# A change to a kernel

A Trainium2 kernel in raw Bass. Each change is traced through the code before it is run; then its result is given, and at the end why.

## The inputs

From the reference program:

~~~python
kernel_name = 'mk_sandwich_d1_jaxref_r4_2120cc'
_drawn_inputs = setup_inputs
def setup_inputs(seed: int=0):
    np.random.seed(seed)
    _w = jnp.asarray
    def _L0_attn_setup():
        import jax, jax.numpy as jnp
        import numpy as np
        DIM = 512
        HIDDEN = 1024
        BATCH = 4
        SEQ = 512
        key = jax.random.key(seed)
        ks = jax.random.split(key, 4)
        scale_in = 1.0 / np.sqrt(DIM)
        scale_out = 1.0 / np.sqrt(HIDDEN)
        return {'x': jax.random.normal(ks[0], (BATCH, SEQ, DIM), dtype=jnp.float32), 'W_in': jax.random.normal(ks[1], (HIDDEN, DIM), dtype=jnp.float32) * scale_in, 'b_in': jnp.zeros((HIDDEN,), dtype=jnp.float32), 'W_out': jax.random.normal(ks[2], (DIM, HIDDEN), dtype=jnp.float32) * scale_out, 'b_out': jnp.zeros((DIM,), dtype=jnp.float32), 'gamma': jnp.ones((HIDDEN,), dtype=jnp.float32), 'beta': jnp.zeros((HIDDEN,), dtype=jnp.float32)}
    _L0_attn_in = _L0_attn_setup()
    def _L0_ffn_setup():
        import jax, jax.numpy as jnp
        import numpy as np
        B, S, H, I = (1, 64, 512, 1536)
        def _quantized_matmul(x, w, scale):
            wq = w.astype(jnp.float8_e4m3fn).astype(x.dtype)
            y = jnp.einsum('bsi,io->bso', x, wq)
            return y * scale
        key = jax.random.key(seed)
        ks = jax.random.split(key, 7)
        return {'x': jax.random.normal(ks[0], (B, S, H), dtype=jnp.float32), 'gate_w': jax.random.normal(ks[1], (H, I), dtype=jnp.float32) * 0.02, 'up_w': jax.random.normal(ks[2], (H, I), dtype=jnp.float32) * 0.02, 'down_w': jax.random.normal(ks[3], (I, H), dtype=jnp.float32) * 0.02, 'gate_scale': jax.random.uniform(ks[4], (I,), dtype=jnp.float32, minval=0.5, maxval=1.5), 'up_scale': jax.random.uniform(ks[5], (I,), dtype=jnp.float32, minval=0.5, maxval=1.5), 'down_scale': jax.random.uniform(ks[6], (H,), dtype=jnp.float32, minval=0.5, maxval=1.5)}
    _L0_ffn_in = _L0_ffn_setup()
    _d = {'L0_attn_x': _L0_attn_in['x'], 'L0_attn_W_in': _L0_attn_in['W_in'], 'L0_attn_b_in': _L0_attn_in['b_in'], 'L0_attn_W_out': _L0_attn_in['W_out'], 'L0_attn_b_out': _L0_attn_in['b_out'], 'L0_attn_gamma': _L0_attn_in['gamma'], 'L0_attn_beta': _L0_attn_in['beta'], 'L0_ffn_gate_w': _L0_ffn_in['gate_w'], 'L0_ffn_up_w': _L0_ffn_in['up_w'], 'L0_ffn_down_w': _L0_ffn_in['down_w'], 'L0_ffn_gate_scale': _L0_ffn_in['gate_scale'], 'L0_ffn_up_scale': _L0_ffn_in['up_scale'], 'L0_ffn_down_scale': _L0_ffn_in['down_scale']}
    _x0 = _d['L0_attn_x']
    _d['L0_attn_x'] = jax.random.normal(jax.random.fold_in(jax.random.key(seed), 1), (2, 1024, 512), dtype=_x0.dtype)
    del _x0
    return _d
def setup_inputs(seed=0):
    import zlib
    import numpy as np
    out = dict(_drawn_inputs(seed))
    spreads = {'L0_attn_b_in': (0.0, 0.1),
     'L0_attn_b_out': (0.0, 0.1),
     'L0_attn_gamma': (1.0, 0.2),
     'L0_attn_beta': (0.0, 0.1)}
    factors = {}
    for name, (base, spread) in spreads.items():
        noise = np.random.default_rng([zlib.crc32(name.encode()), seed]).standard_normal(out[name].shape)
        drawn = base * np.exp(spread * noise) if base else spread * noise
        out[name] = jnp.asarray(drawn.astype(out[name].dtype))
    for name, factor in factors.items():
        out[name] = (out[name] * factor).astype(out[name].dtype)
    return out
~~~

## The kernel

This version passes the check below. Parts that the changes do not touch are left out, as marked.

~~~python
from contextlib import ExitStack
from dataclasses import dataclass, field
import concourse.bass as bass
from concourse import mybir
P = 128
F32 = mybir.dt.float32
F32R = mybir.dt.float32r
I32 = mybir.dt.int32
ALU = mybir.AluOpType
ACT = mybir.ActivationFunctionType
AX_X = mybir.AxisListType.X
LN_EPS = 1e-5
# ... lines 13 to 41 left out
class Timetable:
    def __init__(self, last_step):
        self.jobs = {}
        self.last_step = last_step
        self.tensor_before = None
    def add(self, engine, name, steps, after, rank, two_ports=False, no_ports=False):
        self.jobs[name] = Job(engine, steps, list(after), rank, two_ports, no_ports)
    def tensor(self, name, steps, after, rank=0.0):
        after = list(after)
        if self.tensor_before is not None:
            after.append((self.tensor_before, 0.0))
        self.tensor_before = name
        self.add("tensor", name, steps, after, rank)
    def lay(self):
        open_jobs = {e: [] for e in ENGINE_FREE}
        for name, job in self.jobs.items():
# ... lines 58 to 66 left out
        free = dict(ENGINE_FREE)
        shared_until, pool_until = -60.0, -60.0
        tick = -600
        while len(begin) < len(self.jobs) or running:
# ... lines 71 to 79 left out
            for engine, names in open_jobs.items():
# ... lines 81 to 96 left out
                if engine == "gpsimd" and job.steps > 1 and not job.no_ports and any(
                        self.jobs[v].two_ports and self.jobs[v].ready <= now and self.jobs[v].rank < job.rank
                        for v in open_jobs["vector"]):
# ... lines 100 to 106 stand in the diff
                if engine == "vector" and job.two_ports:
# ... lines 108 to 111 left out
U_STEPS, Y_STEPS, TRANSPOSE_STEPS, GATE_UP_STEPS, DOWN_STEPS, FIRST_U_STEPS, ROUND_STEPS = 7.0, 14.0, 1.0, 3.9, 1.9, 7.4, 2.8
ROOT_STEPS, NORM_STEPS, RESIDUAL_STEPS, LOW_STEPS = 1.7, 2.8, 2.8, 1.6
SIDE_STEPS = 0.95
BEHIND_TENSOR, BEHIND_SIDE, BEHIND_POOL = 1.0, 0.3, 0.5
ISSUE_STEPS, LOAD_STEPS, LOAD_LANDS = 1.0, 1.5, 7.0
# ... lines 117 to 138 stand in the diff
    TH = T // batch
    def side(engine, name, after, rank, steps=SIDE_STEPS, two_ports=False):
        t.add(engine, name, steps, after, rank, two_ports)
    def rank(n, k):
        return 100.0 * n + k
    def pair(*name):
        return [(*name, h) for h in range(2)]
    def norm_x(n, after, k):
        for b in range(batch):
            for h in range(2):
                side("vector", ("x_half", n, b, h), after, k)
            side("vector", ("x_whole", n, b), [(v, 0.0) for v in pair("x_half", n, b)], k)
# ... lines 151 to 170 stand in the diff
        side("vector", ("y_whole", n, b), [(v, 0.0) for v in pair("y_half", n, b)], k)
        side("gpsimd", ("y_root", n, b), [(("y_whole", n, b), 0.2)], k, ROOT_STEPS)
# ... lines 173 to 179 stand in the diff
                side("vector", ("residual", n, b, h), [(("y_norm", n, b, h), 0.2)], k, two_ports=True)
# ... lines 181 to 187 left out
    def transpose_x1(n, b, after, k):
        t.tensor(("t2", n, b), TRANSPOSE_STEPS, [(v, 0.2) for v in pair("r_norm", n, b)] + after, k)
        for h in range(2):
# ... lines 191 to 209 stand in the diff
        if n < LAST:
            side("gpsimd", ("z_norm", n, b), [(("z_root", n, b), 0.0)], k, NORM_STEPS)
            done = [("z_norm", n, b)]
        else:
            for h in range(2):
                side("vector", ("z_norm", n, b, h), [(("z_root", n, b), BEHIND_POOL)], k, two_ports=True)
            done = pair("z_norm", n, b)
        if n < LAST or b < batch - 1:
            side("gpsimd", ("z_add", n, b), [(v, 0.2) for v in done], k, RESIDUAL_STEPS)
        else:
            for h in range(2):
                side("vector", ("z_add", n, b, h), [(v, 0.2) for v in done], k)
    def load(name, after, parts=1):
        t.add("sync", name, ISSUE_STEPS * parts, after, 0.0)
# ... lines 224 to 235 stand in the diff
    def weights():
        before = {}
        def behind(strand, name):
            after = [(before[strand], 0.0)] if strand in before else []
            before[strand] = name
            return after
        for i in range(NP):
# ... lines 243 to 250 left out
            if by_transfer(i):
# ... lines 252 to 257 left out
                t.add("gpsimd", ("settle", i), SETTLE_ISSUE_STEPS,
# ... lines 259 to 264 stand in the diff
                j = bank_before(i)
# ... lines 266 to 271 left out
            for h in range(2):
                side("vector", ("peak", i, h), done(i) + behind("peak", ("peak", i, h)) + [(peaks_from, 0.0)], PEAK_RANK + 0.01 * i)
# ... lines 274 to 279 stand in the diff
    for j in range(KH):
# ... lines 281 to 284 left out
        for jj in range(4):
            side("scalar", ("first_u_copy", q, jj), [(("first_u", q), BEHIND_TENSOR)], 0)
    norm_x(1, x_landed[1], -2)
    for b in range(batch):
# ... lines 289 to 295 stand in the diff
        x_landed[n] = load(("x_load", n), [(("t1", n - 1, b), X_BEHIND if n < 4 else 0.3) for b in range(batch)], parts=batch)
        norm_x(n, x_landed[n], rank(n - 1, 10) if n > 2 else X2)
# ... lines 298 to 358 stand in the diff
        down(LAST, i, rank(NB, 9))
# ... lines 360 to 366 left out
def recurrent_sandwich_kernel(nc, x, w_in_t, w_out_t, b_in, beta, gamma, b_out, gate_w, up_w, down_w,
                              gate_scale, up_scale, down_scale, identity, out):
    batch, seq, dim = x.shape
    hidden = w_in_t.shape[1]
    inner = gate_w.shape[1]
    KD = dim // P
    KH = hidden // P
    KI = inner // P
    T = 128
    NB = seq // T
    LAST = NB - 1
    CH = KH * batch
    RING = 2 * T
    TOK = batch * T
    HALF = dim // 2
    TH = T // batch
    QUADS = KH // 4
    MS = KH // 2
# ... lines 385 to 387 left out
    with ExitStack() as ctx:
        def sb(name, shape, dt=F32):
            return ctx.enter_context(nc.sbuf_tensor(name, shape, dt))
        def ps(name, shape):
            return ctx.enter_context(nc.psum_tensor(name, shape, F32))
        def sem(name):
            return ctx.enter_context(nc.semaphore(name))
        w_in_sb = sb("w_in_sb", [P, KD, hidden])
# ... lines 396 to 402 left out
        cols = sb("cols", [P, 3, KH])
# ... lines 404 to 408 left out
        pieces = []
# ... lines 410 to 417 left out
        NP = len(pieces)
# ... lines 419 to 421 left out
        x_norm_t = sb("x_norm_t", [P, KD, TOK])
        pairs = sb("pairs", [P, RING, CH, 2])
        pairs_by_batch = pairs[:, :, :, :].rearrange("p s (b j) k -> p s b j k", b=batch)
        x_res = [sb(f"x_res{i}", [P, batch, dim]) for i in range(2)]
        y = sb("y", [P, batch, dim])
# ... lines 427 to 433 stand in the diff
        fused_lo = sb("fused_lo", [P, NF, TOK], F32R)
        z = sb("z", [P, batch, dim])
        OWN = 3
        raw_own = sb("raw_own", [P, OWN, dim])
        raw = [raw_own[:, r, :] for r in range(OWN)] + [z[:, b, :] for b in range(batch)] + [
            x_res[1][:, b, :] for b in range(batch)] + [x1_norm[:, b, :] for b in range(batch)]
        EARLY_RAW, LATE_RAW, EARLY = len(raw), len(raw) - 2 * batch, GATE_UP_PIECES
        raw_of = [i % EARLY_RAW if i < EARLY else (i - EARLY) % LATE_RAW for i in range(NP)]
        raw_use = [raw_of[:i].count(raw_of[i]) for i in range(NP)]
        def raw_before(i):
            return max((j for j in range(i) if raw_of[j] == raw_of[i]), default=None)
        NR = 4
        rounders_own = sb("rounders", [P, NR, dim], F32R)
        rounders = [rounders_own[:, r, :] for r in range(NR)] + [
            x1_lo[:, b * KD // 2:(b + 1) * KD // 2, :].rearrange("p k t -> p (k t)") for b in range(batch)]
        rounder_of = [i % len(rounders) if i < EARLY else (i - EARLY) % NR for i in range(NP)]
# ... lines 450 to 455 left out
        norms = sb("norms", [P, 10, batch])
# ... lines 457 to 470 stand in the diff
            return max((j for j in bank_of if j < i and bank_of[j] == bank_of[i]), default=None)
# ... lines 472 to 474 left out
        s_w_in_in = [sem(f"s_w_in_in{m}") for m in range(MS)]
        s_w_out_in = sem("s_w_out_in")
        s_ident_in = sem("s_ident_in")
        s_raw_in = [sem(f"s_raw_in{r}") for r in range(EARLY_RAW)]
# ... lines 479 to 483 left out
        s_cleared = sem("s_cleared")
        s_bias = sem("s_bias")
# ... lines 486 to 488 left out
        s_peak = sem("s_peak")
# ... lines 490 to 495 stand in the diff
        s_blank = sem("s_blank")
# ... lines 497 to 504 left out
        s_x_norm_t = sem("s_x_norm_t")
# ... lines 506 to 513 stand in the diff
        s_x1 = sem("s_x1")
# ... lines 515 to 520 left out
        s_fused = sem("s_fused")
# ... lines 522 to 541 left out
        def z_normed(tile):
# ... lines 543 to 562 stand in the diff
            return max(i for i in range(EARLY) if raw_of[i] == r)
        def last_in_rounder(r):
            return max(i for i in range(NP) if rounder_of[i] == r)
        def last_rounded_in(bank):
            return tensor_pieces(max(i for i in bank_of if bank_of[i] == bank) + 1)
        at = timetable(NB, T, batch, KH, KI, NP, raw_before, bank_before, rounder_before, PEAKS_FROM)
# ... lines 569 to 577 left out
        def _(eng):
# ... lines 579 to 603 left out
            def load_late():
# ... lines 605 to 609 left out
                for j in range(KH):
# ... lines 611 to 617 stand in the diff
                if n >= 2:
                    eng.wait_ge(s_out_ready, batch * (n - 1))
                for b in range(batch):
                    eng.dma_start(x_res[n % 2][b:P:batch, :, :], x_blocks[n][b]).then_inc(s_x_res_in, 16)
# ... lines 622 to 640 left out
        def _(eng):
# ... lines 642 to 647 left out
            def transpose_x():
                for n in range(NB):
# ... lines 650 to 661 stand in the diff
                            ins = eng.transpose(bank[:, k * P:(k + 1) * P], x_in[:, b, k * P:(k + 1) * P],
                                                ident[:, :])
                        ins.then_inc(s_t1, 1)
            def project_first_u():
                for m in range(MS):
                    yield HEAD + FIRST["first_u"][m]
                    if m == 0:
                        eng.wait_ge(s_x_norm_t, 1)
# ... lines 670 to 677 left out
                for quad in range(QUADS):
# ... lines 679 to 681 left out
                    eng.wait_ge(s_first_u, quad + 1)
# ... lines 683 to 688 left out
                    ins.then_inc(s_u_psum, 1)
            def project_u():
# ... lines 691 to 712 stand in the diff
                for n in range(NB):
                    for b in range(batch):
                        for part in range(4):
                            yield at["y", n, b, part]
# ... lines 717 to 725 stand in the diff
                                    eng.wait_ge(s_x1_lo, batch * (LAST - 1) + b + 1)
                            for j in range(2 * part, 2 * part + 2):
                                ins = eng.matmul(wide[b][:, :],
# ... lines 729 to 731 left out
                        ins.then_inc(s_y_psum, 1)
            def transpose_x1():
                for n in range(NB):
                    for b in range(batch):
                        yield at["t2", n, b]
# ... lines 737 to 743 stand in the diff
                            eng.wait_ge(s_y_copied, 2 * (tile + 1))
                        for k in range(KD):
                            ins = eng.transpose(x1_bank(n, b)[:, k * P:(k + 1) * P], x1_norm[:, b, k * P:(k + 1) * P],
                                                ident[:, :])
                        ins.then_inc(s_t2, 1)
            def gate_up_products():
                for p in range(NB):
                    for i in range(KI):
# ... lines 752 to 754 left out
                            eng.wait_ge(s_x1_lo, batch * (p + 1))
# ... lines 756 to 767 stand in the diff
                                    ins = eng.matmul(gate_up[g][:, v, :], w_q[:, k, i * P:(i + 1) * P],
                                                     part[:, k, :], start=(k == 0 and part is x1_hi),
                                                     stop=(k == KD - 1 and part is x1_lo))
                        ins.then_inc(s_gate_up, 1)
            def down_products():
                for p in range(NB):
                    for i in range(KI):
# ... lines 775 to 781 left out
                        for b in range(batch):
# ... lines 783 to 791 left out
                            if i == KI - 1:
                                ins.then_inc(s_z_psum, 1)
                        if i < KI - 1:
                            ins.then_inc(s_down, 1)
            def round_weights():
                for i in bank_of:
# ... lines 798 to 800 left out
                        eng.wait_ge(s_signed_ident, 2)
# ... lines 802 to 809 stand in the diff
                               ).then_inc(s_rounded, 1)
# ... lines 811 to 813 left out
        def _(eng):
            def clear():
# ... lines 816 to 844 stand in the diff
            def whole_stats(w, tile):
# ... lines 846 to 1030 left out
        def _(eng):
            def warm_up():
# ... lines 1033 to 1035 left out
                eng.wait_ge(s_bias, 1)
# ... lines 1037 to 1041 left out
            def copy_x():
                for n in range(NB):
# ... lines 1044 to 1054 stand in the diff
                        ins.then_inc(s_x_norm_t, 1)
            def copy_first_u():
                parts = [(0, m, wide[m], 2) for m in range(MS)] + [(1, quad, wide[quad], 4) for quad in range(QUADS)]
                for part, (g, m, bank, columns) in enumerate(parts):
                    for jj in range(columns):
                        yield HEAD + FIRST["first_u_copy"][m] + jj if g == 0 else at["first_u_copy", m, jj]
                        j = columns * m + jj
                        if jj == 0:
                            eng.wait_ge(s_u_psum, part + 1)
# ... lines 1064 to 1067 left out
                                ACT.Identity, bias=u_bias[:, j:j + 1])
                    ins.then_inc(s_first_u, 1)
# ... lines 1070 to 1088 stand in the diff
                for t in range(NB * T):
# ... lines 1090 to 1097 stand in the diff
                        for h in range(2):
# ... lines 1099 to 1149 left out
        def _(eng):
            def prepare():
                yield HEAD
                eng.memset(minus_half[:, :], -0.5).then_inc(s_minus_half, 1)
                eng.wait_ge(s_minus_half, 1)
# ... lines 1155 to 1192 left out
            def low_parts():
                for p in range(NB):
                    for i in range(KI):
                        yield at["low", p, i]
                        f = i % NF
                        eng.wait_ge(s_fused_hi, KI * p + i + 1)
                        eng.tensor_tensor(fused_lo[:, f, :], fused[:, f, :],
                                          fused_hi[:, f, :].bitcast(F32), ALU.subtract).then_inc(s_fused_lo, 1)
            def add_constants():
                for i in range(NP):
                    if not by_transfer(i):
                        continue
                    yield at["add", i]
                    eng.wait_ge(s_raw_in[raw_of[i]], 16 * (raw_use[i] + 1))
                    eng.wait_ge(s_constant, i + 1)
                    eng.dma_start(raw[raw_of[i]], rounders[rounder_of[i]].bitcast(F32),
                                  accum_op=ALU.add).then_inc(s_summed[raw_of[i]], 16)
            def settle_weights():
                for i in range(NP):
                    if not by_transfer(i):
                        continue
                    yield at["settle", i]
# ... lines 1215 to 1221 stand in the diff
            weave(*strands)
# ... lines 1223 to 1255 left out
~~~

## The check

Each version is built for the chip and then run in the instruction-level simulator with its race detector on. The run must end, and the outputs must be finite and agree with the reference within bounds. A version can fail by a data race, a semaphore race, a deadlock, NaN or inf, wrong values, a read of memory that it has not written, or a refusal by the build. The simulator fills memory that was never written with NaN and refuses most reads of bytes that still belong to an earlier tile.

## Change 1, to the kernel above

~~~diff
--- before.py
+++ after.py
@@ -100,7 +100,10 @@
                     continue
                 names.remove(name)
                 begin[name] = now
-                free[engine] = now + job.steps
+                steps = job.steps
+                if engine not in ("vector", "scalar") and 0 <= now < self.last_step:
+                    steps *= PACE
+                free[engine] = now + steps
                 running.append((free[engine], name))
                 if engine == "gpsimd" and not job.no_ports:
                     pool_until = free[engine]
@@ -117,22 +120,39 @@
 ADD_ISSUE_STEPS, SETTLE_ISSUE_STEPS, SUM_STEPS, SUM_LANDS = 2.2, 1.9, 3.0, 6.0
 ENGINE_FREE = {"tensor": -4.0, "vector": -18.0, "scalar": -1.5, "gpsimd": -20.0, "sync": -24.0, "dma": -9.5}
 LAG = 3
+NG, NF = 2, 3
+PACE = 1.05
 DOWN_RANK, NEGATE_RANK, ISSUE_RANK, PEAK_RANK, FIRST_X1_RANK = 20.0, 0.0, -2.0, 150.0, -4.0
-Y_AT_CHUNK = (3, 10)
-LATE_Y_AT_CHUNK = {0: (4, 12), 1: (4, 11), 5: (2, 8), 6: (3, 11)}
+FIRST_Y_AT_CHUNK = 4
+BETWEEN = {
+    1: {1: "y023", 9: "y1", 11: "x0 x1", 13: "u0", 14: "u1", 15: "u2 t0 u3 t1 Y001"},
+    2: {1: "y023", 7: "y1", 9: "x0 x1", 10: "u0", 12: "u1", 14: "u2", 15: "u3 t0 t1 Y0"},
+    3: {6: "y1", 8: "x0 x1", 9: "u0", 10: "u1", 11: "u2", 14: "u3", 15: "Y001 t0 t1 Y023"},
+    4: {4: "y101", 5: "y123", 7: "x0 x1", 8: "u0", 9: "u1", 10: "u2", 11: "u3", 14: "Y001", 15: "Y023 t0 t1 Y101"},
+    5: {1: "y123", 12: "t0", 13: "t1", 14: "Y001", 15: "Y023"},
+    6: {6: "y1", 12: "t0 t1"},
+}
 GATE_UP_PIECES = 24
 TENSOR_FIRST = 16
 X2 = -1.2
 X_BEHIND = 8.0
-PEAKS_FROM = 60.0
+PEAKS_FROM = 120.0
 WARM_PRODUCTS = 4
+POOL_PIECES = (7, 11, 15, 19, 23)
+ADD_STEPS, LIFT_RANK = 2.7, 0.0
 W_OUT_FROM, W_OUT_EVERY = 8.0, 6.0
 def by_transfer(i):
     return i >= 28 or i in (9, 13, 17, 21)
+def by_pool(i):
+    return i in POOL_PIECES
+def pool_pieces(i):
+    return sum(by_pool(k) for k in range(i))
+def by_tensor(i):
+    return not by_transfer(i) and not by_pool(i)
 def transfer_pieces(i):
     return sum(by_transfer(k) for k in range(i))
 def tensor_pieces(i):
-    return i - transfer_pieces(i)
+    return sum(by_tensor(k) for k in range(i))
 def timetable(NB, T, batch, KH, KI, NP, raw_before, bank_before, rounder_before, peaks_from):
     t = Timetable(NB * T)
     LAST = NB - 1
@@ -151,20 +171,27 @@
             side("gpsimd", ("x_root", n, b), [(("x_whole", n, b), 0.2)], k, ROOT_STEPS)
             side("gpsimd", ("x_norm", n, b), [(("x_root", n, b), 0.0)], k, NORM_STEPS)
     def transpose_x(n, b, k):
-        t.tensor(("t1", n, b), TRANSPOSE_STEPS, [(("x_norm", n, b), 0.2)], k)
+        after = [(v, 0.2) for v in pair("y_copy", n - 2, b)] if n >= 4 else []
+        if n == 3:
+            after = [(("fuse", 0, KI - NG + b), 0.2)]
+        t.tensor(("t1", n, b), TRANSPOSE_STEPS, [(("x_norm", n, b), 0.2)] + after, k)
         for h in range(2):
             side("scalar", ("t1_copy", n, b, h), [(("t1", n, b), 0.5)], k)
     def project_u(n, m, k):
-            after = [((*("t1_copy", n, b), h), 0.2) for b in range(batch) for h in range(2)]
+            g = m // 2
+            after = [(v, 0.2) for v in pair("t1_copy", n, g)]
             if m >= 2:
                 after += [(("u_copy", n, m - 2, q), 0.2) for q in range(4)]
             t.tensor(("u", n, m), U_STEPS, after, k)
+            free = [((n - 2) * T + TH * (g + 1), 1.0)] if n > 1 else []
             for q in range(4):
-                side("scalar", ("u_copy", n, m, q), [(("u", n, m), BEHIND_TENSOR)], k)
-    def project_y(n, b, k):
-        for part in range(4):
+                side("scalar", ("u_copy", n, m, q), [(("u", n, m), BEHIND_TENSOR)] + free, k)
+    def project_y(n, b, k, parts=range(4)):
+        for part in parts:
             t.tensor(("y", n, b, part), Y_STEPS / 4,
                      [(T * n + TH * (b + 1), 0.5)] + (w_out_landed + rows_landed if (n, b) == (0, 0) else []), k)
+        if 3 not in parts:
+            return
         for h in range(2):
             side("vector", ("y_copy", n, b, h), [(("y", n, b, 3), BEHIND_TENSOR)], k)
             side("vector", ("y_half", n, b, h), [(("y_copy", n, b, h), 0.0)], k)
@@ -173,7 +200,8 @@
         for h in range(2):
             side("vector", ("y_norm", n, b, h), [(("y_root", n, b), BEHIND_POOL)], k, two_ports=True)
         if n < LAST or b < batch - 1:
-            side("gpsimd", ("residual", n, b), [(v, 0.2) for v in pair("y_norm", n, b)], k, RESIDUAL_STEPS)
+            side("gpsimd", ("residual", n, b),
+                 [(v, 0.2) for v in pair("y_norm", n, b)] + [(("landed", "x_res", n), LOAD_LANDS)], k, RESIDUAL_STEPS)
             summed = [("residual", n, b)] * 2
         else:
             for h in range(2):
@@ -191,19 +219,19 @@
             side("scalar", ("x1_high", n, b, h), [(("t2", n, b), 0.5)], k)
             side("vector", ("x1_low", n, b, h), [(("t2", n, b), 0.5)] + [(v, 0.4) for v in pair("x1_high", n, b)], k)
     def gate_up(p, i, after, k):
-        if KI * p + i >= 3:
-            after = after + [(("fuse", *divmod(KI * p + i - 3, KI)), 0.1)]
+        if KI * p + i >= NG:
+            after = after + [(("fuse", *divmod(KI * p + i - NG, KI)), 0.1)]
         t.tensor(("gate_up", p, i), GATE_UP_STEPS, after, k)
         side("scalar", ("gate", p, i), [(("gate_up", p, i), BEHIND_TENSOR)], k)
         side("vector", ("fuse", p, i), [(("gate", p, i), BEHIND_SIDE)], k)
-        before = [(("down", *divmod(KI * p + i - 3, KI)), 0.1)] if KI * p + i >= 3 else []
+        before = [(("down", *divmod(KI * p + i - NF, KI)), 0.1)] if KI * p + i >= NF else []
         side("scalar", ("high", p, i), [(("fuse", p, i), BEHIND_SIDE)] + before, k)
         side("gpsimd", ("low", p, i), [(("high", p, i), 0.1)], k, LOW_STEPS)
     def down(p, i, k, after=()):
         t.tensor(("down", p, i), DOWN_STEPS, [(("low", p, i), 0.1), *after], k)
-    def norm_z(n, b, after, k):
+    def norm_z(n, b, after, k, k_copy=None):
         for h in range(2):
-            side("vector", ("z_copy", n, b, h), [(after, BEHIND_TENSOR)], k)
+            side("vector", ("z_copy", n, b, h), [(after, BEHIND_TENSOR)], k if k_copy is None else k_copy)
             side("vector", ("z_half", n, b, h), [(("z_copy", n, b, h), 0.0)], k)
         side("vector", ("z_whole", n, b), [(v, 0.0) for v in pair("z_half", n, b)], k)
         side("gpsimd", ("z_root", n, b), [(("z_whole", n, b), 0.2)], k, ROOT_STEPS)
@@ -224,12 +252,18 @@
         t.add("dma", ("landed", *name), LOAD_STEPS * parts, [(name, 0.0)], 0.0)
         return [(("landed", *name), LOAD_LANDS)]
     def done(i):
+        if by_pool(i):
+            return [(("drop", i), 0.3)]
         return [(("settled", i), SUM_LANDS)] if by_transfer(i) else [(v, 0.2) for v in pair("take", i)]
     def read(i):
+        if by_pool(i):
+            return [(("drop", i), 0.3)]
         return [(("settled", i), SUM_LANDS)] if by_transfer(i) else [(("round", i), 0.3)]
     def unrounded(i):
         if by_transfer(i):
             return [(("summed", i), SUM_LANDS)] + [(v, 0.2) for v in pair("negate", i)]
+        if by_pool(i):
+            return [(("drop", i), 0.3)]
         return [(("round", i), 0.3)]
     def converted(pieces):
         return [v for i in pieces for v in done(i)]
@@ -259,6 +293,10 @@
                       [(("summed", i), SUM_LANDS)] + [(v, 0.2) for v in pair("negate", i)]
                       + behind("settle", ("settle", i)), ISSUE_RANK, no_ports=True)
                 t.add("dma", ("settled", i), SUM_STEPS, [(("settle", i), 0.0)], 0.0)
+            elif by_pool(i):
+                side("gpsimd", ("lift", i), [(("constant", i), 0.3)] + behind("lift", ("drop", i)), LIFT_RANK + 0.01 * i,
+                     ADD_STEPS)
+                side("gpsimd", ("drop", i), [(("lift", i), 0.1)], LIFT_RANK + 0.01 * i, ADD_STEPS)
             else:
                 k = -1 + 0.01 * i if i < TENSOR_FIRST else 98 + 0.01 * i
                 after = [(("constant", i), 0.2)] + behind("round", ("round", i))
@@ -274,6 +312,8 @@
         for step in range(4):
             after = [(v, 0.0) for v in pair("peak", NP - 1)] if step == 0 else [(("guard", step - 1), 0.0)]
             side("vector", ("guard", step), after + (done(NP - 1) if step == 3 else []), PEAK_RANK)
+    for n in range(2):
+        load(("x_res", n), [(T * n + 40.0, 0.0)], parts=batch)
     x_landed = {1: load(("x_load", 1), [(-18.0, 0.0)], parts=batch)}
     rows_landed = load(("rows",), [(2.0, 0.0)], parts=3)
     w_out_landed = []
@@ -289,7 +329,7 @@
         transpose_x(1, b, -1.5)
     for m in range(2):
         project_u(1, m, 3)
-    project_y(0, 0, 60)
+    project_y(0, 0, -4.5)
     for m in range(2, KH // 2):
         project_u(1, m, 3)
     def next_x(n):
@@ -298,61 +338,83 @@
     next_x(2)
     for b in range(batch):
         transpose_x(2, b, rank(1, 0))
+    project_u(2, 0, 3.5)
+    project_u(2, 1, 3.5)
     project_y(0, 1, -5)
-    project_u(2, 0, rank(1, 4))
-    project_u(2, 1, rank(1, 4))
     def split_next(p, tiles):
         for b in tiles:
             if p == 0:
-                scaled = [(("take", i, h), 0.1) for i in range(NP) if not by_transfer(i) for h in range(2)]
+                scaled = [(("take", i, h), 0.1) for i in range(NP) if by_tensor(i) for h in range(2)]
             elif p < LAST - 1:
                 scaled = [((*("z_copy", p - 1, b), h), 0.1) for h in range(2)]
             else:
                 scaled = [(("y_copy", p, b, h), 0.1) for h in range(2)]
-            transpose_x1(p, b, scaled, rank(p + 1, 5) if p > 0 else FIRST_X1_RANK)
+            transpose_x1(p, b, scaled, rank(p, 6) if p > 1 else rank(p + 1, 5) if p > 0 else FIRST_X1_RANK)
+    def lay_first(p, n):
+        for m in range(2, KH // 2):
+            project_u(n, m, rank(n - 1, 4))
+            split_next(0, [m - 2])
+        next_x(n + 1)
+        low = [(v, 0.2) for b in range(batch) for v in pair("x1_low", p, b)]
+        for i in range(KI):
+            after = list(low) if i == 0 else []
+            if i % 4 == 0:
+                after += converted(range(2 * i, 2 * i + 8))
+            if i == 2:
+                after += converted(i for i in range(NP) if by_tensor(i))
+            if i == FIRST_Y_AT_CHUNK:
+                project_y(p + 1, 0, rank(n - 1, 6))
+            gate_up(p, i, after, rank(n - 1, 7) + 0.1 * i)
+            if i >= LAG:
+                down(p, i - LAG, rank(n - 1, 7) + 0.1 * i, after=converted([GATE_UP_PIECES + i - LAG]))
+        project_y(p + 1, 1, rank(n - 1, 6))
+        for i in range(KI - LAG, KI):
+            if i == KI - LAG:
+                for b in range(batch):
+                    transpose_x(3, b, rank(n, 0))
+            if i == KI - 1:
+                project_u(3, 0, rank(n, 4))
+            down(p, i, rank(n - 1, 9), after=converted([GATE_UP_PIECES + i]))
+        project_u(3, 1, rank(n, 4))
+        split_next(1, [0])
+        project_u(3, 2, rank(n, 4))
+        split_next(1, [1])
+        project_u(3, 3, rank(n, 4))
+        project_y(2, 0, rank(n, 6), [0, 1])
+    def lay_between(p, item):
+        kind, number = item[0], int(item[1])
+        parts = [int(c) for c in item[2:]] or range(4)
+        if kind == "y":
+            project_y(p + 1, number, rank(p + 1, 8), parts)
+        elif kind == "Y":
+            project_y(p + 2, number, rank(p + 2, 6), parts)
+        elif kind == "x":
+            transpose_x(p + 3, number, rank(p + 1, 0))
+        elif kind == "u":
+            project_u(p + 3, number, rank(p + 1, 4))
+        elif kind == "t":
+            split_next(p + 1, [number])
+    lay_first(0, 2)
     for p in range(LAST):
         n = p + 2
+        if p > 0:
+            if n + 1 <= LAST:
+                next_x(n + 1)
+            for i in range(KI + LAG + 1):
+                for item in BETWEEN[p].get(i, "").split():
+                    lay_between(p, item)
+                if i < KI:
+                    low = [(v, 0.2) for b in range(batch) for v in pair("x1_low", p, b)] if i == 0 else []
+                    gate_up(p, i, low, rank(n - 1, 4.5) + 0.01 * i)
+                if LAG <= i < KI + LAG:
+                    down(p, i - LAG, rank(n - 1, 7 if i < KI else 9) + 0.1 * i)
+        for b in range(batch):
+            norm_z(p, b, ("down", p, KI - 1), rank(n - 1, 20) if p > 0 else rank(n, 30), rank(n - 1, 5) if p > 0 else None)
         if n <= LAST:
-            for m in range(2 if p == 0 else 1, KH // 2):
-                if m == 2:
-                    split_next(p, range(batch) if p > 0 else [0])
-                if m == 3 and p == 0:
-                    split_next(p, [1])
-                project_u(n, m, rank(n - 1, 4))
-        if n + 1 <= LAST:
-            next_x(n + 1)
-        low = [((*("x1_low", p, b), h), 0.2) for b in range(batch) for h in range(2)]
-        for i in range(KI):
-            after = list(low) if i == 0 else []
-            if p == 0 and i % 4 == 0:
-                after += converted(range(2 * i, 2 * i + 8))
-            if p == 0 and i == 2:
-                after += converted(i for i in range(NP) if not by_transfer(i))
-            for b in range(batch):
-                if i == LATE_Y_AT_CHUNK.get(p, Y_AT_CHUNK)[b]:
-                    project_y(p + 1, b, rank(n - 1, 6))
-            gate_up(p, i, after, rank(n - 1, 7) + 0.1 * i)
-            if i >= LAG:
-                down(p, i - LAG, rank(n - 1, 7) + 0.1 * i, after=converted([GATE_UP_PIECES + i - LAG]) if p == 0 else ())
-        for i in range(KI - LAG, KI):
-            if i == KI - LAG and KI == LATE_Y_AT_CHUNK.get(p, Y_AT_CHUNK)[1]:
-                project_y(p + 1, 1, rank(n - 1, 6))
-            if n + 1 <= LAST and i == KI - LAG:
-                for b in range(batch):
-                    transpose_x(n + 1, b, rank(n, 0))
-            if n + 1 <= LAST and i == KI - 1:
-                project_u(n + 1, 0, rank(n, 4))
-            if p == LAST - 2 and i == KI - 1:
-                split_next(p + 1, range(batch))
-            if p == LAST - 1 and i == KI - LAG + 1:
-                split_next(LAST, [0])
-            down(p, i, rank(n - 1, 9), after=converted([GATE_UP_PIECES + i]) if p == 0 else ())
-        for b in range(batch):
-            norm_z(p, b, ("down", p, KI - 1), rank(n, 30))
-    split_next(LAST, [batch - 1])
+            load(("x_res", n), [(("z_add", p, b), 0.2) for b in range(batch)], parts=batch)
     for i in range(KI):
         low = [((*("x1_low", LAST, b), h), 0.2) for b in range(batch) for h in range(2)] if i == 0 else []
-        gate_up(LAST, i, low, rank(NB, 7) + 0.1 * i)
+        gate_up(LAST, i, low, rank(LAST, 4.5) + 0.01 * i)
         if i >= LAG:
             down(LAST, i - LAG, rank(NB, 7) + 0.1 * i)
     for i in range(KI - LAG, KI):
@@ -427,7 +489,6 @@
         x1_norm = sb("x1_norm", [P, batch, dim])
         x1_hi = sb("x1_hi", [P, KD, TOK], F32R)
         x1_lo = sb("x1_lo", [P, KD, TOK], F32R)
-        NF = 3
         gated = sb("gated", [P, NF, TOK])
         fused = sb("fused", [P, NF, TOK])
         fused_hi = sb("fused_hi", [P, NF, TOK], F32R)
@@ -457,14 +518,13 @@
         var_eps = {w: norms[:, i, :] for i, w in enumerate("xyrz")}
         rstd = {w: norms[:, 4 + i, :] for i, w in enumerate("xyrz")}
         minus_mean = {w: norms[:, 8 + i, :] for i, w in enumerate("xz")}
-        recur = ps("recur", [P, 2, CH, 2])
-        preact = recur[:, 0, :, :]
-        factors = recur[:, 1, :, :]
+        recur = [ps(f"recur{b}", [P, 2, KH, 2]) for b in range(batch)]
+        preact = [recur[b][:, 0, :, :] for b in range(batch)]
+        factors = [recur[b][:, 1, :, :] for b in range(batch)]
         wide = [ps(f"wide{i}", [P, 512]) for i in range(4)]
-        NG = 3
         gate_up = [ps(f"gate_up{i}", [P, 2, TOK]) for i in range(NG)]
-        round_banks = [gate_up[NG - 1][:, :, :].rearrange("p v t -> p (v t)"), wide[2][:, :], wide[3][:, :]]
-        bank_of = {i: tensor_pieces(i) % len(round_banks) for i in range(NP) if not by_transfer(i)}
+        round_banks = [wide[2 + b][:, :] for b in range(batch)]
+        bank_of = {i: tensor_pieces(i) % len(round_banks) for i in range(NP) if by_tensor(i)}
         def sums_into_raw(i):
             return sum(by_transfer(j) and raw_of[j] == raw_of[i] for j in range(i + 1))
         def bank_before(i):
@@ -490,6 +550,8 @@
         s_constant = sem("s_constant")
         s_rounded = sem("s_rounded")
         s_taken = sem("s_taken")
+        s_lifted = sem("s_lifted")
+        s_dropped = sem("s_dropped")
         s_summed = [sem(f"s_summed{r}") for r in range(EARLY_RAW)]
         s_settled = [sem(f"s_settled{r}") for r in range(EARLY_RAW)]
         s_negated = sem("s_negated")
@@ -506,8 +568,8 @@
         s_u_psum = sem("s_u_psum")
         s_u_rows = sem("s_u_rows")
         s_first_u = sem("s_first_u")
-        s_preact = sem("s_preact")
-        s_state = sem("s_state")
+        s_preact = [sem(f"s_preact{b}") for b in range(batch)]
+        s_state = [sem(f"s_state{b}") for b in range(batch)]
         s_y_psum = sem("s_y_psum")
         s_y_copied = sem("s_y_copied")
         s_y_norm = sem("s_y_norm")
@@ -543,20 +605,28 @@
             return tile + 1 if tile < batch * LAST else 2 * (tile + 1) - batch * LAST
         def x1_bank(n, b):
             return wide[b] if n >= LAST - 1 else wide[2 + b]
+        def x_bank(n, b):
+            return wide[b][:, :] if n >= 4 else gate_up[b][:, :, :].rearrange("p v t -> p (v t)")
         def wait_rounded(eng, i):
             if by_transfer(i):
                 eng.wait_ge(s_settled[raw_of[i]], 16 * sums_into_raw(i))
+            elif by_pool(i):
+                eng.wait_ge(s_dropped, pool_pieces(i + 1))
             else:
                 eng.wait_ge(s_taken, 2 * tensor_pieces(i + 1))
         def wait_raw_read(eng, i):
             if by_transfer(i):
                 eng.wait_ge(s_settled[raw_of[i]], 16 * sums_into_raw(i))
+            elif by_pool(i):
+                eng.wait_ge(s_dropped, pool_pieces(i + 1))
             else:
                 eng.wait_ge(s_rounded, tensor_pieces(i + 1))
         def wait_constant_read(eng, i):
             if by_transfer(i):
                 eng.wait_ge(s_summed[raw_of[i]], 16 * sums_into_raw(i))
                 eng.wait_ge(s_negated, 2 * transfer_pieces(i + 1))
+            elif by_pool(i):
+                eng.wait_ge(s_dropped, pool_pieces(i + 1))
             else:
                 eng.wait_ge(s_rounded, tensor_pieces(i + 1))
         def last_in_raw(r):
@@ -611,7 +681,7 @@
                     yield at["w_out", j]
                     eng.dma_start(w_out_sb[:, j, :], w_out_t[j * P:(j + 1) * P, :]).then_inc(s_w_out_in, 16)
             def load_residual(n):
-                yield T * n + 40.0
+                yield at["x_res", n]
                 if n == 1:
                     for b in range(batch):
                         wait_raw_read(eng, last_in_raw(OWN + batch + b))
@@ -650,12 +720,14 @@
                     for b in range(batch):
                         yield at["t1", n, b]
                         tile = n * batch + b
-                        bank = gate_up[b][:, :, :].rearrange("p v t -> p (v t)")
+                        bank = x_bank(n, b)
                         if tile == 0:
                             eng.wait_ge(s_ident_in, 16)
                         eng.wait_ge(s_x_norm, x_normed(tile))
-                        if n >= 3:
-                            eng.wait_ge(s_fused, KI * (n - 2) - (NG - b) + 1)
+                        if n >= 4:
+                            eng.wait_ge(s_y_copied, 2 * (batch * (n - 2) + b + 1))
+                        elif n == 3:
+                            eng.wait_ge(s_fused, KI - NG + b + 1)
                         elif n > 0:
                             eng.wait_ge(s_x_norm_t, batch * (n - 1) + b + 1)
                         for k in range(KD):
@@ -691,22 +763,26 @@
                 for n in range(1, NB):
                     for m in range(MS):
                         yield at["u", n, m]
-                        bank = m % 2
-                        if m == 0:
-                            eng.wait_ge(s_x_norm_t, batch * (n + 1))
+                        g, bank = divmod(m, QUADS)
+                        if bank == 0:
+                            eng.wait_ge(s_x_norm_t, batch * n + g + 1)
                         if m >= 2:
                             eng.wait_ge(s_u_rows, MS * (n - 1) + m - 1)
                         elif n == 1:
                             eng.wait_ge(s_first_u, MS + bank + 1)
+                        elif n == 2 and bank == 1:
+                            eng.wait_ge(s_u_rows, MS)
+                        elif n <= 3:
+                            eng.wait_ge(s_y_copied, 2 * (batch * (n - 2) + bank + 1))
                         else:
-                            eng.wait_ge(s_y_copied, 2 * (batch * (n - 2) + bank + 1))
-                        if n == 1 and m == 2:
-                            eng.wait_ge(s_y_copied, 2)
-                        for jj in range(2):
-                            j = 2 * m + jj
+                            eng.wait_ge(s_x_norm_t, batch * n + bank + 1)
+                        if (n, m) in ((1, 2), (2, 3)):
+                            eng.wait_ge(s_y_copied, 2 * n)
+                        for jj in range(4):
+                            j = 4 * bank + jj
                             for k in range(KD):
-                                ins = eng.matmul(wide[bank][:, jj * TOK:(jj + 1) * TOK],
-                                                 w_in_sb[:, k, j * P:(j + 1) * P], x_norm_t[:, k, :],
+                                ins = eng.matmul(wide[bank][:, jj * P:(jj + 1) * P],
+                                                 w_in_sb[:, k, j * P:(j + 1) * P], x_norm_t[:, k, g * P:(g + 1) * P],
                                                  start=(k == 0), stop=(k == KD - 1))
                         ins.then_inc(s_u_psum, 1)
             def project_y():
@@ -717,9 +793,12 @@
                             if part == 0:
                                 if n == 0 and b == 0:
                                     eng.wait_ge(s_w_out_in, 16 * KH)
-                                eng.wait_ge(s_state, n * T + (b + 1) * TH)
+                                for c in range(batch):
+                                    eng.wait_ge(s_state[c], n * T + (b + 1) * TH)
                                 if n == 0 and b == 0:
                                     eng.wait_ge(s_u_rows, 1)
+                                elif n == 0:
+                                    eng.wait_ge(s_u_rows, MS + 2)
                                 elif n < LAST:
                                     eng.wait_ge(s_u_rows, MS * n + 2 + b + 1)
                                 else:
@@ -737,7 +816,7 @@
                         tile = n * batch + b
                         eng.wait_ge(s_x1_norm, 2 * (tile + 1))
                         if n == 0:
-                            eng.wait_ge(s_taken, 2 * last_rounded_in(1 + b))
+                            eng.wait_ge(s_taken, 2 * last_rounded_in(b))
                         elif n < LAST - 1:
                             eng.wait_ge(s_z_scaled, 2 * (tile - batch + 1))
                         else:
@@ -756,12 +835,10 @@
                         if p == 0 and i % 4 == 0:
                             for piece in range(2 * i, 2 * i + 8):
                                 wait_rounded(eng, piece)
-                        if i < batch and p < LAST - 1:
+                        if i < NG and p < 2:
                             eng.wait_ge(s_x_norm_t, batch * (p + 2) + i + 1)
-                        elif chunk >= NG:
+                        else:
                             eng.wait_ge(s_fused, chunk - NG + 1)
-                        else:
-                            eng.wait_ge(s_taken, 2 * last_rounded_in(0))
                         for v, w_q in enumerate((gate_q, up_q)):
                             for k in range(KD):
                                 for part in (x1_hi, x1_lo):
@@ -802,8 +879,8 @@
                     eng.wait_ge(s_constant, i + 1)
                     if before is not None:
                         eng.wait_ge(s_taken, 2 * tensor_pieces(before + 1))
-                    elif bank_of[i] > 0:
-                        eng.wait_ge(s_first_u, 2 + bank_of[i])
+                    else:
+                        eng.wait_ge(s_first_u, 3 + bank_of[i])
                     eng.matmul(bank, ident[:, :], raw[raw_of[i]], start=True, stop=False)
                     eng.matmul(bank, signed_ident[:, 0, :], rounders[rounder_of[i]], start=False, stop=False)
                     eng.matmul(bank, signed_ident[:, 1, :], rounders[rounder_of[i]], start=False, stop=True
@@ -816,29 +893,32 @@
                 yield HEAD
                 eng.memset(warm[:, :], 0.0).then_inc(s_warm, 1)
                 eng.memset(fused[:, 0:2, :], 0.0).then_inc(s_blank, 1)
-                eng.memset(factors, 0.0).then_inc(s_cleared, 1)
+                for b in range(batch):
+                    eng.memset(factors[b], 0.0).then_inc(s_cleared, 1)
                 eng.memset(pairs[:, RING - 1, :, 0], 0.0).then_inc(s_cleared, 1)
             def prepare_bias():
                 yield HEAD + 3
                 eng.wait_ge(s_small_in, 48)
                 eng.tensor_tensor(u_bias[:, :], cols[:, 0, :], cols[:, 1, :], ALU.add).then_inc(s_bias, 1)
-                eng.wait_ge(s_cleared, 2)
+                eng.wait_ge(s_cleared, batch + 1)
                 for b in range(batch):
-                    eng.tensor_copy(factors[:, b * KH:(b + 1) * KH, 1], cols[:, 2, :]).then_inc(s_bias, 1)
+                    eng.tensor_copy(factors[b][:, :, 1], cols[:, 2, :]).then_inc(s_bias, 1)
             def recurrence():
                 for t in range(NB * T):
                     yield t - 0.01
                     if t < T and t % TH == 0:
                         eng.wait_ge(s_first_u, MS + QUADS * (t // TH))
-                    elif t % T == 0:
-                        eng.wait_ge(s_u_rows, MS * (t // T))
-                    if t == 0:
-                        eng.wait_ge(s_bias, 1 + batch)
-                    else:
-                        eng.wait_ge(s_state, t)
-                    eng.tensor_tensor_scan(preact.rearrange("p c k -> p (c k)"), factors.rearrange("p c k -> p (c k)"),
-                                           pairs[:, (t - 1) % RING, :, :].rearrange("p c k -> p (c k)"), 0.0,
-                                           ALU.mult, ALU.add).then_inc(s_preact, 1)
+                    elif t % TH == 0:
+                        eng.wait_ge(s_u_rows, QUADS * ((t - T) // TH + 1))
+                    for b in range(batch):
+                        if t == 0:
+                            eng.wait_ge(s_bias, 1 + batch)
+                        else:
+                            eng.wait_ge(s_state[b], t)
+                        eng.tensor_tensor_scan(preact[b].rearrange("p c k -> p (c k)"),
+                                               factors[b].rearrange("p c k -> p (c k)"),
+                                               pairs[:, (t - 1) % RING, b * KH:(b + 1) * KH, :].rearrange(
+                                                   "p c k -> p (c k)"), 0.0, ALU.mult, ALU.add).then_inc(s_preact[b], 1)
             def half_stats(w, src, tile, h):
                 b = tile % batch
                 eng.bn_stats(stats[w][:, b, h, :], src[:, b, halves(h)]).then_inc(s_stats[w], 1)
@@ -1044,11 +1124,13 @@
                     for b in range(batch):
                         for h in range(2):
                             yield at["t1_copy", n, b, h]
-                            bank = gate_up[b][:, :, :].rearrange("p v t -> p (v t)")
+                            bank = x_bank(n, b)
                             if h == 0:
                                 eng.wait_ge(s_t1, n * batch + b + 1)
-                                if b == 0 and n > 0:
-                                    eng.wait_ge(s_u_psum, MS * n + QUADS)
+                                if n == 1:
+                                    eng.wait_ge(s_u_psum, MS + QUADS * b)
+                                elif n > 1:
+                                    eng.wait_ge(s_u_psum, MS * (n - 1) + QUADS * (b + 2))
                             ks = slice(h * KD // 2, (h + 1) * KD // 2)
                             ins = eng.copy(x_norm_t[:, ks, b * P:(b + 1) * P],
                                            bank[:, halves(h)].rearrange("p (k t) -> p k t", t=P))
@@ -1070,19 +1152,20 @@
             def copy_u():
                 for n in range(1, NB):
                     for m in range(MS):
-                        for q in range(2 * batch):
-                            yield at["u_copy", n, m, q]
-                            jj, g = divmod(q, batch)
-                            j = 2 * m + jj
-                            if q == 0:
+                        g, bank = divmod(m, QUADS)
+                        for jj in range(4):
+                            yield at["u_copy", n, m, jj]
+                            j = 4 * bank + jj
+                            if jj == 0:
                                 eng.wait_ge(s_u_psum, MS * n + QUADS + m + 1)
-                                if m == 0 and n > 1:
-                                    eng.wait_ge(s_preact, (n - 1) * T)
+                                if bank == 0 and n > 1:
+                                    for c in range(batch):
+                                        eng.wait_ge(s_preact[c], (n - 2) * T + (g + 1) * TH)
                             for first, count, slots in input_slots(n * T + g * TH, n * T + (g + 1) * TH):
-                                at_bank = jj * TOK + g * P + first * batch
+                                at_bank = jj * P + first * batch
                                 ins = eng.activation(
                                     pairs_by_batch[:, slots, :, j, 1].rearrange("p s b -> p (s b)"),
-                                    wide[m % 2][:, at_bank:at_bank + count * batch], ACT.Identity,
+                                    wide[bank][:, at_bank:at_bank + count * batch], ACT.Identity,
                                     bias=u_bias[:, j:j + 1])
                         ins.then_inc(s_u_rows, 1)
             def recurrence():
@@ -1090,8 +1173,10 @@
                     yield t - 0.01
                     if t % TH == 0 and t >= RING:
                         eng.wait_ge(s_y_psum, (t - RING) // TH + 1)
-                    eng.wait_ge(s_preact, t + 1)
-                    eng.activation(pairs[:, t % RING, :, 0], preact[:, :, 1], ACT.Tanh).then_inc(s_state, 1)
+                    for b in range(batch):
+                        eng.wait_ge(s_preact[b], t + 1)
+                        eng.activation(pairs[:, t % RING, b * KH:(b + 1) * KH, 0], preact[b][:, :, 1],
+                                       ACT.Tanh).then_inc(s_state[b], 1)
             def high_x1():
                 for n in range(NB):
                     for b in range(batch):
@@ -1215,7 +1300,20 @@
                     eng.wait_ge(s_negated, 2 * transfer_pieces(i + 1))
                     eng.wait_ge(s_summed[raw_of[i]], 16 * sums_into_raw(i))
                     eng.dma_start(pieces[i][1], raw[raw_of[i]], accum_op=ALU.add).then_inc(s_settled[raw_of[i]], 16)
-            strands = [prepare(), low_parts(), add_constants(), settle_weights()]
+            def round_pieces():
+                for i in range(NP):
+                    if not by_pool(i):
+                        continue
+                    yield at["lift", i]
+                    eng.wait_ge(s_raw_in[raw_of[i]], 16 * (raw_use[i] + 1))
+                    eng.wait_ge(s_constant, i + 1)
+                    eng.tensor_tensor(raw[raw_of[i]], raw[raw_of[i]], rounders[rounder_of[i]].bitcast(F32),
+                                      ALU.add).then_inc(s_lifted, 1)
+                    yield at["drop", i]
+                    eng.wait_ge(s_lifted, pool_pieces(i + 1))
+                    eng.tensor_tensor(pieces[i][1], raw[raw_of[i]], rounders[rounder_of[i]].bitcast(F32),
+                                      ALU.subtract).then_inc(s_dropped, 1)
+            strands = [prepare(), low_parts(), round_pieces(), add_constants(), settle_weights()]
             for b in range(batch):
                 strands += [roots("x", b, "x_root"), roots("y", b, "y_root"), roots("r", b, "r_root"),
                             roots("z", b, "z_root"), normalize_x(b), normalize_z(b), add_residual(b), add_x1(b)]
~~~

### Trace

**Step 1. Hunks in order.**
- `lay`: steps of tensor, gpsimd, sync and dma jobs are scaled by `PACE`.
- Constants: `NG, NF = 2, 3`, `BETWEEN`, `POOL_PIECES`; `by_pool` and `by_tensor`.
- Timetable: deps of t1, u, u_copy, residual and gate_up; `x_res` loads as jobs; `lift`/`drop` jobs; `lay_first` and `lay_between`.
- PSUM: `recur` becomes two tensors, `gate_up` two, `round_banks` are wide[2], wide[3].
- Semaphores: `s_lifted`, `s_dropped`, and `s_preact`/`s_state` per batch.
- `x_bank`: wide[b] from n=4. Tensor: waits of t1, u, y, t2, gate_up and round.
- Vector: two scans per step. Scalar: t1_copy, copy_u, two tanhs. Gpsimd: `round_pieces`.

Sizes: batch 2, KD 4, KH 8, KI 12, T 128, TH 64, MS 4, QUADS 2, RING 256, NB 8.

**Step 2. PSUM space.** Before: recur 1, wide 4, gate_up 3. After: 2 + 4 + 2 = 8 banks. Each `recur[b]` holds 32 fp32. If both shared a bank, ScalarE reading `preact[0]` could collide with a VectorE scan of `preact[1]`. The old 256 B `recur` stood before 2 KiB tensors that must each fit one bank, and the count of exactly eight suits one bank per tensor. The allocator's rule is not printed, so this stays a small residual risk.

**Step 3. Recurrence.** Scan t of batch b waits `s_state[b] >= t`, so tanh t-1 has read `preact[b]`. Tanh t waits `s_preact[b] >= t+1`. Pairs are `(b j)`, so `b*KH:(b+1)*KH` is batch b. Element k=0 has factor 0, so each scan starts clean. `clear` increments `s_cleared` batch + 1 = 3 times and the wait is 3; `s_bias` reaches 3 and t=0 waits 3. All closed.

**Step 4. Inputs to the ring.** Scan t reads slot t-1. `s_u_rows` at t=128 is 2*(0+1)=2, giving u(1,0) and u(1,1), all columns of g=0. At t=192 it is 4; at t=960 it is 2*(13+1)=28, the last. Overwrite: copy_u(2, g=0) waits `s_preact[c] >= 64`, after scans 0..63, the readers of exactly those inputs. At n=7, g=1 the wait is 5*128+128=768, which is right too.

**Step 5. x_norm_t.** `s_u_psum` counts 6 for block 0, then 4 per block. t1_copy(1,0) waits 4, after the g=0 parts; (1,1) waits 6. t1_copy(2,0) waits 4+4=8, which is u(1,1); (2,1) waits 10. Block 3: 12 and 14. u(n,m) waits `batch*n+g+1`, its own tile. Closed.

**Step 6. wide[0], wide[1] in the first blocks.** Tensor order: u(1,0), u(1,1), y(0,0), u(1,2), u(1,3), t1(2), u(2,0), u(2,1), y(0,1), u(2,2), t2(0,0), u(2,3).
- y(0,0) waits rows 1; u(1,2) waits rows 1 and `s_y_copied` 2.
- u(2,0) waits only `s_y_copied` 2, yet wide[0] last held u(1,2). Is its copy done? u(2,0) also waits `s_x_norm_t` 5, raised by t1_copy(2,0). That copy needs t1(2,0), issued after u(1,3). u_copy(1,2) becomes ready one step after u(1,2), about seven steps earlier, and has rank 3 against 100, so it stands earlier on ScalarE. The Trainium skill calls that queue strict FIFO. The order holds.
- u(2,1) waits rows 4, y(0,1) rows 6, u(2,2) rows 5, u(2,3) rows 6 and `s_y_copied` 4. Each names the bank's last reader.

**Step 7. Later blocks.** y(1,0) waits rows 7 and y(1,1) rows 8. u(3,0) waits `s_y_copied` 6 and u(3,1) waits 8. t1(4,b) into wide[b] waits 10+2b, y(2,b) copied. u(4,bank) waits `s_x_norm_t` 9 or 10, so t1's result was read. y(3,0) waits rows 15, u(4,2). y(6,0) waits 27, u(7,2). y(7,b) waits `s_x1_lo` 12+b+1, after t2(6,b) in the same bank. No gap.

**Step 8. gate_up banks.** Chunks 0 and 1 wait `s_x_norm_t` 5 and 6, after t1(2,b). t1(3,b) waits fused 11+b, chunks 10 and 11, the last in banks 0 and 1. Chunks 12 and 13 wait 7 and 8. Other chunks wait `chunk-1`. Closed; the line picking `g` is left out.

**Step 9. BETWEEN coverage.** y: (2,0) is split over `lay_first` and p=1; (2,1) and (3,0) start in p=1; (3,1) and (4,0) in p=2; (4,1) and (5,0) in p=3; (5,1), (6,0) and half of (6,1) in p=4; the rest and (7,0) in p=5; (7,1) in p=6. Parts rise in order. x and u 4..7 come in p=1..4, t2(2..7) in p=1..6. t2(2) at i=15 follows down(1,11) at i=14, which z_copy needs. Between split parts of a y, nothing else writes that wide bank: t2(4) and t2(5) use wide[2+b]. Complete.

**Step 10. Deadlock.** Tanh 512 needs y(2,0), which is ready at 320. Blocks cost about 130 tensor steps, 137 with `PACE`, so y stays well inside its 192 steps of slack. u(5..7) come roughly 50 to 80 steps before need. Residual(n) needs x_res(n), which needs z_add(n-2); down(n-2,11) comes before t2(n). No cycle. x_res(1) at step 168 needs drop 23; gate_up(0,8) needs it as well, and loads end far earlier.

**Step 11. Weight rounding.** Lift waits `s_raw_in` and `s_constant`; drop waits `s_lifted`. Operands are SBUF only, legal for GpSimd. Reuse of raw and rounder waits `s_dropped >= pool_pieces(i+1)`: 1 for piece 7, 5 for piece 23. The arithmetic is add then subtract in fp32, as the rounding needs. First tensor pieces wait `s_first_u` 3 and 4, wide[2] and wide[3] copied; t2(0,b) waits the last taken in bank b. The `take` loop is left out; `round_weights` iterates `bank_of`, which now excludes pool pieces.

**Step 12. Weighing.** No fault is found. The riskiest access is u(2,0) overwriting wide[0], closed by `eng.wait_ge(s_x_norm_t, batch * n + g + 1)` with ScalarE's order. Residual doubt lies in the placement of `recur` and in the unseen loops. A pass is forecast.

Verdict before the run: it passes the check (chance of passing: 77 in 100).

### Result

The version passed the check.

## Why change 1 passed

A near version failed with a data race:

~~~text
PsumBankConflict: PSUM bank conflict (core 0): PE WRITE(wide1) and the earlier Activation READ(wide1) both use PSUM bank 3, partitions 0-31, and nothing orders them: the earlier instruction is Activation instruction #1660 and engine PE is only synchronized with Activation instructions through #1654.
Prior Instruction I-12047 : ACT TensorCopy out=[dt.float32@x_norm_t_set+640:[[1024, 128], [256, 2], [1, 128]]] in=[dt.float32@wide1_set+256:[[512, 128], [1, 256]]]  update:S[s_x_norm_t]++1
[cut]
~~~

From that version to this one:

~~~diff
--- before.py
+++ after.py
@@ -126,10 +126,10 @@
 FIRST_Y_AT_CHUNK = 4
 BETWEEN = {
-    1: {1: "y023", 8: "y1", 10: "x0 x1", 12: "u0", 14: "u1", 15: "u2 t0 u3 t1 Y001"},
+    1: {1: "y023", 9: "y1", 11: "x0 x1", 13: "u0", 14: "u1", 15: "u2 t0 u3 t1 Y001"},
     2: {1: "y023", 7: "y1", 9: "x0 x1", 10: "u0", 12: "u1", 14: "u2", 15: "u3 t0 t1 Y0"},
-    3: {5: "y1", 7: "x0 x1", 8: "u0", 9: "u1", 11: "u2", 14: "u3", 15: "Y001 t0 t1 Y023"},
-    4: {3: "y101", 4: "y123", 6: "x0 x1", 7: "u0", 8: "u1", 9: "u2", 10: "u3", 14: "Y001", 15: "Y023 t0 t1 Y1"},
-    5: {12: "t0", 13: "t1", 14: "Y001", 15: "Y023"},
-    6: {4: "y1", 12: "t0 t1"},
+    3: {6: "y1", 8: "x0 x1", 9: "u0", 10: "u1", 11: "u2", 14: "u3", 15: "Y001 t0 t1 Y023"},
+    4: {4: "y101", 5: "y123", 7: "x0 x1", 8: "u0", 9: "u1", 10: "u2", 11: "u3", 14: "Y001", 15: "Y023 t0 t1 Y101"},
+    5: {1: "y123", 12: "t0", 13: "t1", 14: "Y001", 15: "Y023"},
+    6: {6: "y1", 12: "t0 t1"},
 }
 GATE_UP_PIECES = 24
@@ -139,5 +139,5 @@
 PEAKS_FROM = 120.0
 WARM_PRODUCTS = 4
-POOL_PIECES = (5, 7, 11, 15, 19, 23, 25, 27)
+POOL_PIECES = (7, 11, 15, 19, 23)
 ADD_STEPS, LIFT_RANK = 2.7, 0.0
 W_OUT_FROM, W_OUT_EVERY = 8.0, 6.0
@@ -353,6 +353,6 @@
     def lay_first(p, n):
         for m in range(2, KH // 2):
+            project_u(n, m, rank(n - 1, 4))
             split_next(0, [m - 2])
-            project_u(n, m, rank(n - 1, 4))
         next_x(n + 1)
         low = [(v, 0.2) for b in range(batch) for v in pair("x1_low", p, b)]
@@ -775,4 +775,6 @@
                         elif n <= 3:
                             eng.wait_ge(s_y_copied, 2 * (batch * (n - 2) + bank + 1))
+                        else:
+                            eng.wait_ge(s_x_norm_t, batch * n + bank + 1)
                         if (n, m) in ((1, 2), (2, 3)):
                             eng.wait_ge(s_y_copied, 2 * n)
~~~

In the passing version `x_bank` puts the transposes of x for n >= 4 into `wide[b]`, the banks that `project_u` writes next. The easiest place to break is `u(n, 1)`. It has m = 1, so g = 0 and bank = 1. The wait `batch * n + g + 1` covers only tile (n, 0), whose data left wide[0]. `t1_copy(n, 1)` may still be reading wide[1]. The added branch `eng.wait_ge(s_x_norm_t, batch * n + bank + 1)` asks for 10 at n = 4, which is raised only by the second tile's copy.

The near version lacks this branch. Its message names PE WRITE(wide1) against an Activation TensorCopy that reads `wide1_set+256` into `x_norm_t_set+640` and increments `s_x_norm_t`. That is the half h = 1 of tile b = 1 (640 = 512 + 128). The message does not name the PE instruction, but in the tensor order the next write of wide[1] after `t1(n, 1)` is `u(n, 1)`; which block n >= 4 it was is not shown.

The bank-conflict rule comes from the message. The Trainium skill's PSUM page agrees: TensorE writing and ScalarE reading one bank and quadrant together raises an error. In the kernel before the change, `eng.wait_ge(s_x_norm_t, batch * (n + 1))` and transposes held in the `gate_up` banks protected this place.

The trace in hindsight. The forecast was right. Step 7 decided it: "u(4,bank) waits `s_x_norm_t` 9 or 10, so t1's result was read" is the wait that the near version lacks. 

Step 12 ranked u(2,0) as riskiest; that access also holds, but the near version broke on wide1.

Step 2's doubt about `recur` is settled for the simulator: the message puts wide1 in bank 3, which fits recur0, recur1 and wide0 in banks 0 to 2. Steps 6 and 10 rest on timetable estimates. Steps 4, 8 and 11 rest partly on left-out lines (`input_slots`, the choice of `g`, the `take` loop). The pass found no fault in them; chip behaviour was not run.

To carry over. When a change moves a transpose's output into PSUM banks that later matmuls overwrite, check for each matmul that its wait counts the copy out of its own bank, not only the copy that produced its operand.
